# A change to a kernel

A Trainium2 kernel in Tile. Each change is traced through the code before it is run; then its result is given, and at the end why.

## The inputs

From the reference program:

~~~python
kernel_name = 'mk_macaron_d2_jaxref_r4_6c9dce'
~~~

The reference program's inputs, by name, type and shape:

~~~text
L0_attn_x: float32 [2, 2048, 256]
L0_attn_W_in: float32 [256, 512]
L0_attn_conv_w: float32 [256, 1, 3]
L0_attn_W_B: float32 [256, 16]
L0_attn_W_C: float32 [256, 16]
L0_attn_W_delta: float32 [256, 256]
L0_attn_delta_base: float32 [256]
L0_attn_W_tau: float32 [256, 256]
L0_attn_A_log: float32 [256, 16]
L0_attn_W_out: float32 [256, 256]
L0_ffn_w_gate: float32 [704, 256]
L0_ffn_w_up: float32 [704, 256]
L0_ffn_w_down: float32 [256, 704]
L1_attn_W_qkv: float32 [256, 3072]
L1_attn_W_o1: float32 [1024, 256]
L1_attn_W_o2: float32 [256, 256]
L1_attn_gamma: float32 [256]
L1_ffn_Wg: float32 [256, 16]
L1_ffn_bg: float32 [16]
L1_ffn_W1: float32 [16, 256, 1024]
L1_ffn_b1: float32 [16, 1024]
L1_ffn_W2: float32 [16, 1024, 256]
L1_ffn_b2: float32 [16, 256]
~~~

## The kernel

This version passes the check below. Parts that the changes do not touch are left out, as marked.

~~~python
from contextlib import ExitStack
import concourse.bass as bass
import concourse.tile as tile
from concourse import mybir
from concourse._compat import with_exitstack
# ... lines 6 to 15 stand in the diff
KD = D // P
W = 512
NG = B * L // W
GT = W // P
TPB = L // P
GPB = L // W
FF = 704
FFH = FF // 2
NFF = (FF + P - 1) // P
FPB = 16
FPW = KD * FF
NS = 16
NE, CAP, HID = 16, 256, 1024
NH = HID // P
HEADS, HD = 16, 64
INNER = HEADS * HD
# ... lines 32 to 34 left out
class Block:
    def __init__(self, ctx, tc, a):
        self.ctx, self.tc, self.nc, self.a = ctx, tc, tc.nc, a
        nc = self.nc
        cp = ctx.enter_context(tc.tile_pool(name="const", bufs=1))
        self.cp = cp
        self.small = ctx.enter_context(tc.tile_pool(name="small", bufs=4))
        self.ident = cp.tile([P, P], F32, name="ident")
        nc.gpsimd.memset(self.ident, 1.0)
        nc.gpsimd.affine_select(
            out=self.ident, in_=self.ident, compare_op=ALU.is_equal, fill=0.0,
            base=0, pattern=[[-1, P]], channel_multiplier=1,
# ... lines 47 to 56 stand in the diff
        for j, s in enumerate(srcs):
            st = self.small.tile([P, 6], F32, name="bst")
            nc.vector.bn_stats(st, s)
            nc.vector.bn_aggr(mv[:, j, :], st)
        ve = self.small.tile([P, n], F32, name="ve")
        nc.vector.tensor_scalar(ve, mv[:, :, 1], EPS, None, ALU.add)
        rs = self.small.tile([P, n], F32, name="rs")
        nc.gpsimd.tensor_tensor(rs, ve, self.nhalf[:, :n], ALU.pow)
        return mv, rs
    def ln_apply(self, dst, src, st, j):
        mv, rs = st
        self.nc.vector.tensor_scalar(
            dst, src, mv[:, j, 0:1], rs[:, j : j + 1], ALU.subtract, ALU.mult
        )
    def transpose(self, out, in_):
        n = in_.shape[0]
        self.nc.tensor.transpose(out, in_, self.ident[:n, :n])
    def mm(self, out, pairs):
        for i, (lhsT, rhs) in enumerate(pairs):
            self.nc.tensor.matmul(out, lhsT, rhs, start=i == 0, stop=i == len(pairs) - 1)
    def fp4(self, pool, src, n):
# ... lines 78 to 83 left out
        def new(name):
            return pool.tile([P, f], F32, name=f"{name}{f}")[:n]
        scale = self.small.tile([P, FPW // FPB], F32, name="fscale")
        amax = self.small.tile([P, FPW // FPB], F32, name="famax")
        sc, am, stt = scale[:n, :nb], amax[:n, :nb], nc.vector.scalar_tensor_tensor
        nc.vector.tensor_reduce(am, blocks(src), axis=AX.X, op=ALU.max, apply_absolute_value=True)
# ... lines 90 to 94 left out
        rec = self.small.tile([P, FPW // FPB], F32, name="frec")
        nc.vector.reciprocal(rec[:n, :nb], scale[:n, :nb])
        half = self.small.tile([P, FPW // FPB], F32, name="fhalf")
# ... lines 98 to 101 left out
        hi, lo = new("fhi"), new("flo")
# ... lines 103 to 117 left out
    def ffn_weights(self, wp):
# ... lines 119 to 122 left out
        with self.tc.tile_pool(name="fw", bufs=1) as sp, self.tc.tile_pool(
            name="fwp", bufs=4, space=PSUM
        ) as pp:
            whole = FF // P
            for name, dst in (("L0_ffn_w_gate", self.wgT), ("L0_ffn_w_up", self.wuT)):
                for r0, m, n in ((0, whole, P), (whole * P, 1, FF - whole * P)):
                    raw = sp.tile([P, whole, D], F32, name="fwraw")[:n, :m, :]
# ... lines 130 to 133 left out
                    for r in range(m):
                        ps = pp.tile([P, KD, P], F32, name="fwt")
                        for k in range(KD):
                            at = r * D + k * P
                            self.transpose(ps[:, k, :n], q[:, at : at + P])
                        at = r0 + r * P
                        nc.scalar.copy(dst[:, :, at : at + n], ps[:, :, :n])
            raw = sp.tile([P, KD, FF], F32, name="fwraw2")
# ... lines 142 to 145 left out
            for c in range(NFF):
                n = min(P, FF - c * P)
                ps = pp.tile([P, KD, P], F32, name="fwt")
                for r in range(KD):
                    at = r * FF + c * P
                    self.transpose(ps[:n, r, :], q[:, at : at + n])
                nc.scalar.copy(self.wdT[:n, c, :], ps[:n].rearrange("p r d -> p (r d)"))
    def ffn(self):
        nc = self.nc
        with self.tc.tile_pool(name="ff", bufs=3) as sp, self.tc.tile_pool(
# ... lines 156 to 166 stand in the diff
                for k in range(KD):
                    self.transpose(ps[:, k, :], xq[:, k * P : (k + 1) * P])
                xT = sp.tile([P, KD, P], F32, name="fxT")
                nc.scalar.copy(xT, ps[:, :KD, :])
                h = sp.tile([P, FF], F32, name="fh")
                for hf in range(2):
                    cols = slice(hf * FFH, (hf + 1) * FFH)
                    pg = pp.tile([P, FFH], F32, name="fpg")
# ... lines 175 to 181 left out
            def second(i, h):
                hq = self.fp4(sp, h, P)
                hT = sp.tile([P, NFF, P], F32, name="fhT")
                for c0 in range(0, NFF, GT):
                    ps = pp.tile([P, GT, P], F32, name="ftr")
                    for c in range(c0, min(NFF, c0 + GT)):
                        n = min(P, FF - c * P)
                        self.transpose(ps[:n, c - c0, :], hq[:, c * P : c * P + n])
                        if n < P:
                            nc.scalar.copy(hT[:n, c, :], ps[:n, c - c0, :])
                    whole = min(FF // P, c0 + GT)
                    nc.scalar.copy(hT[:, c0:whole, :], ps[:, : whole - c0, :])
# ... lines 194 to 202 stand in the diff
                for j in range(GT):
                    held.append(first(g * GT + j, xq[:, j * D : (j + 1) * D]))
                    if len(held) > 2:
                        second(*held.pop(0))
                xq = ahead
            for h in held:
                second(*h)
    def mamba(self):
        nc, a, tc = self.nc, self.a, self.tc
        with ExitStack() as cx:
            wp = cx.enter_context(tc.tile_pool(name="mw", bufs=1))
            bp = cx.enter_context(tc.tile_pool(name="mb", bufs=1))
            sp = cx.enter_context(tc.tile_pool(name="ms", bufs=2))
            pp = cx.enter_context(tc.tile_pool(name="mp", bufs=2, space=PSUM))
            py = cx.enter_context(tc.tile_pool(name="mpy", bufs=1, space=PSUM))
            def rows(name, n):
                t = wp.tile([P, KD, n], F32, name=f"m{name}")
                src = a[f"L0_attn_{name}"]
# ... lines 221 to 243 left out
            nc.vector.tensor_scalar(ah, am, 0.5, None, ALU.mult)
            tiny = wp.tile([P, 1], F32, name="mtiny")
            nc.vector.memset(tiny, 1e-6)
            sel = wp.tile([2 * NS, 2 * NS, P], F32, name="msel")
            nc.gpsimd.memset(sel, 1.0)
            nc.gpsimd.affine_select(
                out=sel, in_=sel, compare_op=ALU.is_equal, fill=0.0,
                base=0, pattern=[[-1, 2 * NS], [0, P]], channel_multiplier=1,
# ... lines 252 to 268 stand in the diff
                            ps,
                            [(w_in[:, k, m * P : (m + 1) * P], xT[:, k, :]) for k in range(KD)],
                        )
                        if m < KD:
                            nc.scalar.copy(raw[:, m, 1 + g * W : 1 + (g + 1) * W], ps)
                        else:
                            nc.scalar.activation(
                                gate[:, m - KD, g * W : (g + 1) * W], ps, AF.Silu
                            )
            def convolve(raw, val):
                for g in range(GPB):
                    for k in range(KD):
                        c = sp.tile([P, W], F32, name="mcv")
                        at = [raw[:, k, g * W + o : g * W + o + W] for o in range(3)]
# ... lines 283 to 319 left out
            def scan(b, g, bc, delta, dv, gate, carry):
                cols = slice(g * W, (g + 1) * W)
                ys = [py.tile([P, W], F32, name=f"my{k}") for k in range(KD)]
                for s in range(NS):
# ... lines 324 to 329 left out
                    for k in range(KD):
# ... lines 331 to 343 left out
                        nc.gpsimd.tensor_tensor(th, th, bs, ALU.mult)
                        nc.vector.tensor_tensor_scan(
                            h, ea, th, carry[:, k, one] if g else 0.0, ALU.mult, ALU.add
                        )
                        nc.gpsimd.tensor_copy(carry[:, k, one], h[:, W - 1 : W])
                        nc.vector.tensor_tensor(hc, h, pc, ALU.mult)
                        nc.tensor.matmul(ys[k], self.ident, hc, start=s == 0, stop=s == NS - 1)
                yg = sp.tile([P, KD, W], F32, name="myg", bufs=1)
# ... lines 352 to 363 stand in the diff
                val = bp.tile([P, KD, L], F32, name="mval")
                carry = bp.tile([P, KD, NS], F32, name="mcarry")
                nc.gpsimd.memset(raw[:, :, 0:1], 0.0)
                nc.gpsimd.memset(raw[:, :, L + 1 : L + 2], 0.0)
                project(b, raw, gate)
                convolve(raw, val)
                ahead = steps(0, val)
# ... lines 371 to 377 stand in the diff
            wp = cx.enter_context(tc.tile_pool(name="ew", bufs=1))
            sp = cx.enter_context(tc.tile_pool(name="es", bufs=3))
            pp = cx.enter_context(tc.tile_pool(name="ep", bufs=2, space=PSUM))
            pl = cx.enter_context(tc.tile_pool(name="epl", bufs=1, space=PSUM))
            def load(e):
                w1 = sp.tile([P, KD, HID], F32, name="ew1")
                nc.sync.dma_start(out=w1, in_=a["L1_ffn_W1"][e].rearrange("(k p) h -> p k h", p=P))
                w2 = sp.tile([P, NH, D], F32, name="ew2")
                nc.sync.dma_start(out=w2, in_=a["L1_ffn_W2"][e].rearrange("(k p) d -> p k d", p=P))
                b2 = sp.tile([P, D], F32, name="eb2")
                nc.sync.dma_start(out=b2, in_=a["L1_ffn_b2"][e].partition_broadcast(P))
                return w1, w2, b2
# ... lines 390 to 409 left out
            slots = iota("eslots", CAP, 0, 1, 0)
# ... lines 411 to 413 left out
            before = wp.tile([P, P], F32, name="ebefore")
            nc.gpsimd.memset(before, 1.0)
            nc.gpsimd.affine_select(
                out=before, in_=before, compare_op=ALU.is_gt, fill=0.0,
                base=0, pattern=[[1, P]], channel_multiplier=-1,
            )
            ones = wp.tile([P, P], F32, name="eones")
# ... lines 421 to 431 stand in the diff
                        self.transpose(ps[:, k, :], xn[:, k * P : (k + 1) * P])
                    xT = sp.tile([P, KD, P], F32, name="exT")
                    nc.scalar.copy(xT, ps)
                    self.mm(plog[:, i, :], [(xT[:, k, :], wg[:, k, :]) for k in range(KD)])
            def by_tile(t):
                return t.unsqueeze(2).to_broadcast([P, NT, NE])
            def by_expert(t):
                return t.unsqueeze(1).to_broadcast([P, NT, NE])
            def new(name, n=NE):
                return wp.tile([P, NT, n] if n else [P, NT], F32, name=name)
# ... lines 442 to 450 left out
            gate = new("egate", 0)
# ... lines 452 to 455 left out
            flat = one.rearrange("p t e -> p (t e)")
# ... lines 457 to 491 left out
            for e in range(NE):
# ... lines 493 to 495 left out
                xT = sp.tile([P, KD, CAP], F32, name="exeT")
# ... lines 497 to 514 left out
                for c in range(CAP // P):
                    ps = pp.tile([P, D], F32, name="epy")
                    self.mm(
                        ps, [(hT[:, h, c * P : (c + 1) * P], w2[:, h, :]) for h in range(NH)]
                    )
                    y = sp.tile([P, D], F32, name="ey")
                    nc.vector.tensor_tensor(y, ps, b2, ALU.add)
# ... lines 522 to 767 stand in the diff
        aps[name] = nc.dram_tensor(
            f"in_{name}", v.shape, mybir.dt.from_np(v.dtype), kind="ExternalInput"
        ).ap()
    out = nc.dram_tensor("out_x", (B * L, D), F32, kind="ExternalOutput").ap()
    with tile.TileContext(nc) as tc:
        macaron(tc, aps, out)
    r = run_bass_kernel_spmd(nc, [arrays], core_ids=[0])
    return r.results[0]["out_x"].reshape(B, L, D)
~~~

## The check

Each version is built for the chip and then run in the instruction-level simulator with its race detector on. The run must end, and the outputs must be finite and agree with the reference within bounds. A version can fail by a data race, a semaphore race, a deadlock, NaN or inf, wrong values, a read of memory that it has not written, or a refusal by the build. The simulator fills memory that was never written with NaN and refuses most reads of bytes that still belong to an earlier tile. Tile gives a tile its slot at its first write; tiles of one tag take their slots in the order in which the code first writes them, while other ready work may be reordered; a deadlock over slots is found when the kernel is built.

## Change 1, to the kernel above

~~~diff
--- before.py
+++ after.py
@@ -6,10 +6,13 @@
 F32 = mybir.dt.float32
 I32 = mybir.dt.int32
 U32 = mybir.dt.uint32
+F32R = mybir.dt.float32r
+BF16 = mybir.dt.bfloat16
 AF = mybir.ActivationFunctionType
 ALU = mybir.AluOpType
 AX = mybir.AxisListType
 PSUM = bass.MemoryType.PSUM
+DRAM = bass.MemoryType.DRAM
 P = 128
 B, L, D = 2, 2048, 256
 NT = B * L // P
@@ -47,10 +50,41 @@
         )
         self.nhalf = cp.tile([P, GT], F32, name="nhalf")
         nc.gpsimd.memset(self.nhalf, -0.5)
-        self.x = [cp.tile([P, D], F32, name=f"x{i}") for i in range(NT)]
         flat = a["L0_attn_x"].flatten_outer_dims()
-        for i in range(NT):
-            nc.sync.dma_start(out=self.x[i], in_=flat[i * P : (i + 1) * P, :])
+        self.xg = [flat[g * W : (g + 1) * W, :] for g in range(NG)]
+        self.dram = ctx.enter_context(tc.tile_pool(name="xd", bufs=1, space=DRAM))
+        self.part = 0
+    def next_x(self, out):
+        self.part += 1
+        if out is None:
+            self.xo = [self.dram.tile([W, D], F32, name=f"xd{self.part}_{g}") for g in range(NG)]
+        else:
+            self.xo = [out[g * W : (g + 1) * W, :] for g in range(NG)]
+    def load_x(self, pool, g, **kw):
+        x = pool.tile([P, GT, D], F32, name="xg", **kw)
+        self.nc.sync.dma_start(out=x, in_=self.xg[g].rearrange("(j p) d -> p j d", p=P))
+        return x
+    def store_x(self, g, x):
+        self.nc.sync.dma_start(out=self.xo[g].rearrange("(j p) d -> p j d", p=P), in_=x)
+    def move(self, out, in_):
+        self.nc.sync.dma_start(out=out.bitcast(F32), in_=in_.bitcast(F32))
+    def split(self, hi, lo, src):
+        self.nc.scalar.copy(hi, src)
+        self.nc.vector.tensor_tensor(lo, src, hi.bitcast(F32), ALU.subtract)
+    def split_weight(self, wp, sp, name, n):
+        raw = sp.tile([P, KD, n], F32, name=f"{name}raw", bufs=1)
+        self.nc.sync.dma_start(out=raw, in_=self.a[name].rearrange("(k p) n -> p k n", p=P))
+        hi = wp.tile([P, KD, n], F32R, name=f"{name}hi")
+        lo = wp.tile([P, KD, n], F32R, name=f"{name}lo")
+        self.split(hi, lo, raw)
+        return hi, lo
+    def mm3(self, out, pairs):
+        n = len(pairs)
+        for i, ((l_hi, l_lo), (r_hi, r_lo)) in enumerate(pairs):
+            for o, (l, r) in enumerate(((l_hi, r_hi), (l_hi, r_lo), (l_lo, r_hi))):
+                self.nc.tensor.matmul(
+                    out, l, r, start=i == 0 and o == 0, stop=i == n - 1 and o == 2
+                )
     def ln_stats(self, srcs):
         nc, n = self.nc, len(srcs)
         mv = self.small.tile([P, n, 2], F32, name="mv")
@@ -156,11 +190,11 @@
             name="ffp", bufs=2, space=PSUM
         ) as pp:
             def quantized(g):
-                tiles = range(g * GT, (g + 1) * GT)
-                st = self.ln_stats([self.x[i] for i in tiles])
+                xg = xgs[g] = self.load_x(sp, g)
+                st = self.ln_stats([xg[:, j, :] for j in range(GT)])
                 xn = sp.tile([P, GT, D], F32, name="fxn", bufs=2)
-                for j, i in enumerate(tiles):
-                    self.ln_apply(xn[:, j, :], self.x[i], st, j)
+                for j in range(GT):
+                    self.ln_apply(xn[:, j, :], xg[:, j, :], st, j)
                 return self.fp4(sp, xn.rearrange("p j d -> p (j d)"), P)
             def first(i, xq):
                 ps = pp.tile([P, GT, P], F32, name="ftr")
@@ -194,9 +228,11 @@
                 po = pp.tile([P, D], F32, name="fpo")
                 ks = [(c, min(P, FF - c * P)) for c in range(NFF)]
                 self.mm(po, [(hT[:n, c, :], self.wdT[:n, c, :]) for c, n in ks])
-                nc.vector.scalar_tensor_tensor(
-                    self.x[i], po, 0.5, self.x[i], ALU.mult, ALU.add
-                )
+                x = xgs[i // GT][:, i % GT, :]
+                nc.vector.scalar_tensor_tensor(x, po, 0.5, x, ALU.mult, ALU.add)
+                if i % GT == GT - 1:
+                    self.store_x(i // GT, xgs[i // GT])
+            xgs = {}
             held, xq = [], quantized(0)
             for g in range(NG):
                 ahead = quantized(g + 1) if g + 1 < NG else None
@@ -252,17 +288,17 @@
             )
             def project(b, raw, gate):
                 for g in range(GPB):
-                    tiles = range((b * GPB + g) * GT, (b * GPB + g + 1) * GT)
-                    st = self.ln_stats([self.x[i] for i in tiles])
+                    xg = xgs[g] = self.load_x(bp, b * GPB + g, bufs=GPB)
+                    st = self.ln_stats([xg[:, j, :] for j in range(GT)])
                     xT = sp.tile([P, KD, W], F32, name="mxT", bufs=1)
-                    for j, i in enumerate(tiles):
+                    for j in range(GT):
                         xn = sp.tile([P, D], F32, name="mxn")
-                        self.ln_apply(xn, self.x[i], st, j)
+                        self.ln_apply(xn, xg[:, j, :], st, j)
                         ps = pp.tile([P, KD, P], F32, name="mg")
                         for k in range(KD):
                             self.transpose(ps[:, k, :], xn[:, k * P : (k + 1) * P])
                         nc.scalar.copy(xT[:, :, j * P : (j + 1) * P], ps)
-                        nc.gpsimd.tensor_tensor(self.x[i], self.x[i], xn, ALU.add)
+                        nc.gpsimd.tensor_tensor(xg[:, j, :], xg[:, j, :], xn, ALU.add)
                     for m in range(2 * KD):
                         ps = pp.tile([P, W], F32, name="mg")
                         self.mm(
@@ -352,12 +388,14 @@
                 for k in range(KD):
                     nc.vector.tensor_tensor(yg[:, k, :], gate[:, k, cols], ys[k], ALU.mult)
                 for j in range(GT):
-                    i = (b * GPB + g) * GT + j
+                    x = xgs[g][:, j, :]
                     ps = pp.tile([P, D], F32, name="mg")
                     self.mm(
                         ps, [(yg[:, k, j * P : (j + 1) * P], w_out[:, k, :]) for k in range(KD)]
                     )
-                    nc.vector.tensor_tensor(self.x[i], self.x[i], ps, ALU.add)
+                    nc.vector.tensor_tensor(x, x, ps, ALU.add)
+                self.store_x(b * GPB + g, xgs[g])
+            xgs = {}
             for b in range(B):
                 raw = bp.tile([P, KD, L + 2], F32, name="mraw")
                 gate = bp.tile([P, KD, L], F32, name="mgate")
@@ -371,7 +409,7 @@
                 for g in range(GPB):
                     now, ahead = ahead, steps(g + 1, val) if g + 1 < GPB else None
                     scan(b, g, *now, gate, carry)
-    def moe(self, out=None):
+    def moe(self):
         nc, a, tc = self.nc, self.a, self.tc
         with ExitStack() as cx:
             dp = cx.enter_context(tc.tile_pool(name="ed", bufs=1, space=bass.MemoryType.DRAM))
@@ -421,11 +459,12 @@
             nc.gpsimd.memset(ones, 1.0)
             plog = pl.tile([P, NT, NE], F32, name="eplog")
             for g in range(NG):
-                tiles = range(g * GT, (g + 1) * GT)
-                st = self.ln_stats([self.x[i] for i in tiles])
-                for j, i in enumerate(tiles):
+                xg = self.load_x(sp, g)
+                st = self.ln_stats([xg[:, j, :] for j in range(GT)])
+                for j in range(GT):
+                    i = g * GT + j
                     xn = sp.tile([P, D], F32, name="exn")
-                    self.ln_apply(xn, self.x[i], st, j)
+                    self.ln_apply(xn, xg[:, j, :], st, j)
                     nc.sync.dma_start(out=xn_d[i * P : (i + 1) * P, :], in_=xn)
                     ps = pp.tile([P, KD, P], F32, name="eg")
                     for k in range(KD):
@@ -522,246 +561,396 @@
                     r = e * CAP + c * P
                     nc.sync.dma_start(out=y_d[r : r + P, :], in_=y)
             for i in range(NT):
+                if i % GT == 0:
+                    xg = self.load_x(sp, i // GT)
+                x = xg[:, i % GT, :]
                 y = sp.tile([P, D], F32, name="eyg")
                 nc.gpsimd.indirect_dma_start(
                     out=y, out_offset=None, in_=y_d,
                     in_offset=bass.IndirectOffsetOnAxis(ap=rowi[:, i : i + 1], axis=0),
                     bounds_check=NE * CAP - 1, oob_is_err=False,
                 )
-                nc.vector.scalar_tensor_tensor(
-                    self.x[i], y, gate[:, i : i + 1], self.x[i], ALU.mult, ALU.add
-                )
-                if out is not None:
-                    self.store(out, i)
-    def store(self, out, i):
-        self.nc.sync.dma_start(out=out[i * P : (i + 1) * P, :], in_=self.x[i])
+                nc.vector.scalar_tensor_tensor(x, y, gate[:, i : i + 1], x, ALU.mult, ALU.add)
+                if i % GT == GT - 1:
+                    self.store_x(i // GT, xg)
     def attention(self):
+        slots = 2 * HEADS // 2
+        with self.tc.tile_pool(name="ad", bufs=1, space=DRAM) as dp:
+            qk = [
+                [dp.tile([slots, P, L], F32R, name=f"aqk{b}{o}") for o in range(2)]
+                for b in range(B)
+            ]
+            vd = [dp.tile([L, HEADS, 2 * HD], F32R, name=f"avd{b}") for b in range(B)]
+            self.attn_project(qk, vd)
+            self.attn_heads(qk, vd, dp)
+    def attn_project(self, qk, vd):
         nc, a, tc = self.nc, self.a, self.tc
         wqkv = a["L1_attn_W_qkv"].rearrange("(k p) n -> p k n", p=P)
+        half = HD // 2
+        with ExitStack() as cx:
+            wp = cx.enter_context(tc.tile_pool(name="pw", bufs=1))
+            sp = cx.enter_context(tc.tile_pool(name="ps", bufs=2))
+            pq = cx.enter_context(tc.tile_pool(name="pq", bufs=4, space=PSUM))
+            pt = cx.enter_context(tc.tile_pool(name="pt", bufs=2, space=PSUM))
+            rope = wp.tile([P, TPB, 3, half], F32, name="prope")
+            nc.sync.dma_start(out=rope, in_=a["rope"].rearrange("(t p) o d -> p t o d", p=P))
+            w_hi = wp.tile([P, KD, 3 * INNER], F32R, name="pwhi")
+            w_lo = wp.tile([P, KD, 3 * INNER], F32R, name="pwlo")
+            for c in range(3 * INNER // W):
+                cols = slice(c * W, (c + 1) * W)
+                raw = sp.tile([P, KD, W], F32, name="pwraw")
+                nc.sync.dma_start(out=raw, in_=wqkv[:, :, cols])
+                self.split(w_hi[:, :, cols], w_lo[:, :, cols], raw)
+            for b in range(B):
+                for g in range(GPB):
+                    xg = self.load_x(sp, b * GPB + g)
+                    st = self.ln_stats([xg[:, j, :] for j in range(GT)])
+                    for j in range(GT):
+                        i = g * GT + j
+                        tok = slice(i * P, (i + 1) * P)
+                        xn = sp.tile([P, D], F32, name="pxn")
+                        self.ln_apply(xn, xg[:, j, :], st, j)
+                        ps = pt.tile([P, KD, P], F32, name="ptx")
+                        for k in range(KD):
+                            self.transpose(ps[:, k, :], xn[:, k * P : (k + 1) * P])
+                        x_hi = sp.tile([P, KD, P], F32R, name="pxhi")
+                        x_lo = sp.tile([P, KD, P], F32R, name="pxlo")
+                        self.split(x_hi, x_lo, ps)
+                        xs = [(x_hi[:, k, :], x_lo[:, k, :]) for k in range(KD)]
+                        t_hi = sp.tile([P, 4, GT, P], F32R, name="pthi")
+                        t_lo = sp.tile([P, 4, GT, P], F32R, name="ptlo")
+                        vt = sp.tile([P, HEADS, 2, HD], F32R, name="pvt")
+                        for c in range(3 * INNER // W):
+                            cols = slice(c * W, (c + 1) * W)
+                            ps = pq.tile([P, W], F32, name="pqkv")
+                            self.mm3(
+                                ps, [(xs[k], (w_hi[:, k, cols], w_lo[:, k, cols])) for k in range(KD)]
+                            )
+                            if c < 4:
+                                h = ps.rearrange("p (h o d) -> p h o d", o=2, d=half)
+                                def table(o, shape):
+                                    t = rope[:, i, o, :]
+                                    while len(t.shape) < len(shape):
+                                        t = t.unsqueeze(1)
+                                    return t.to_broadcast(shape)
+                                t1 = sp.tile([P, W], F32, name="pt1")
+                                t2 = sp.tile([P, W], F32, name="pt2")
+                                v1 = t1.rearrange("p (h o d) -> p h o d", o=2, d=half)
+                                v2 = t2.rearrange("p (h o d) -> p h o d", o=2, d=half)
+                                nc.vector.tensor_tensor(v1, h, table(0, h.shape), ALU.mult)
+                                for o in range(2):
+                                    nc.vector.tensor_tensor(
+                                        v2[:, :, o, :], h[:, :, 1 - o, :],
+                                        table(1 + o, [P, W // HD, half]), ALU.mult,
+                                    )
+                                nc.gpsimd.tensor_tensor(t1, t1, t2, ALU.add)
+                                pr = pt.tile([P, GT, P], F32, name="ptr")
+                                for t in range(GT):
+                                    self.transpose(pr[:, t, :], t1[:, t * P : (t + 1) * P])
+                                self.split(t_hi[:, c], t_lo[:, c], pr)
+                            else:
+                                c0 = (c - 4) * (W // HD)
+                                hs = slice(c0, c0 + W // HD)
+                                v = ps.rearrange("p (h d) -> p h d", d=HD)
+                                self.split(vt[:, hs, 1, :], vt[:, hs, 0, :], v)
+                        for o, t in enumerate((t_hi, t_lo)):
+                            self.move(
+                                out=qk[b][o].rearrange("s p t -> p s t")[:, :, tok],
+                                in_=t.rearrange("p c s t -> p (c s) t"),
+                            )
+                        self.move(
+                            out=vd[b][tok], in_=vt.rearrange("p h o d -> p h (o d)")
+                        )
+    def attn_heads(self, qk, vd, dp):
+        nc, a, tc = self.nc, self.a, self.tc
         with ExitStack() as cx:
             wp = cx.enter_context(tc.tile_pool(name="aw", bufs=1))
             sp = cx.enter_context(tc.tile_pool(name="as", bufs=2))
-            pp = cx.enter_context(tc.tile_pool(name="ap", bufs=2, space=PSUM))
-            cos = wp.tile([P, L], F32, name="acos")
-            nc.sync.dma_start(out=cos, in_=a["rope_cos"])
-            sin = wp.tile([P, L], F32, name="asin")
-            nc.sync.dma_start(out=sin, in_=a["rope_sin"])
-            wo1 = wp.tile([P, INNER // P, D], F32, name="awo1")
-            nc.sync.dma_start(out=wo1, in_=a["L1_attn_W_o1"].rearrange("(k p) n -> p k n", p=P))
-            wo2 = wp.tile([P, KD, D], F32, name="awo2")
-            nc.sync.dma_start(out=wo2, in_=a["L1_attn_W_o2"].rearrange("(k p) n -> p k n", p=P))
+            pmx = cx.enter_context(tc.tile_pool(name="apm", bufs=2, space=PSUM))
+            psc = cx.enter_context(tc.tile_pool(name="aps", bufs=3, space=PSUM))
+            po_ = cx.enter_context(tc.tile_pool(name="apo", bufs=2, space=PSUM))
+            pg = cx.enter_context(tc.tile_pool(name="apg", bufs=1, space=PSUM))
             gamma = wp.tile([P, D], F32, name="agamma")
             nc.sync.dma_start(out=gamma, in_=a["L1_attn_gamma"].partition_broadcast(P))
-            mqk = wp.tile([P, P], F32, name="amqk")
-            mkq = wp.tile([P, P], F32, name="amkq")
+            wo1 = a["L1_attn_W_o1"].rearrange("(k p) n -> p k n", p=P)
+            wo2 = self.split_weight(wp, sp, "L1_attn_W_o2", D)
+            ib = wp.tile([P, P], BF16, name="aib")
+            nc.vector.tensor_copy(ib, self.ident)
+            mqk = wp.tile([P, P], BF16, name="amqk")
+            mkq = wp.tile([P, P], BF16, name="amkq")
             for m, sign in ((mqk, 1), (mkq, -1)):
                 nc.gpsimd.memset(m, 0.0)
                 nc.gpsimd.affine_select(
                     out=m, in_=m, compare_op=ALU.is_ge, fill=NEG,
                     base=0, pattern=[[-sign, P]], channel_multiplier=sign,
                 )
-            def normed(b):
-                xT = wp.tile([P, KD, L], F32, name="axT")
-                for g in range(GPB):
-                    tiles = range((b * GPB + g) * GT, (b * GPB + g + 1) * GT)
-                    st = self.ln_stats([self.x[i] for i in tiles])
-                    for j, i in enumerate(tiles):
-                        xn = sp.tile([P, D], F32, name="axn")
-                        self.ln_apply(xn, self.x[i], st, j)
-                        ps = pp.tile([P, KD, P], F32, name="ag")
-                        for k in range(KD):
-                            self.transpose(ps[:, k, :], xn[:, k * P : (k + 1) * P])
-                        at = g * W + j * P
-                        nc.scalar.copy(xT[:, :, at : at + P], ps)
-                return xT
-            def values(xT, q):
-                wv = sp.tile([P, KD, 4 * HD], F32, name="awv")
-                c0 = 2 * INNER + q * 4 * HD
-                nc.sync.dma_start(out=wv, in_=wqkv[:, :, c0 : c0 + 4 * HD])
-                v = wp.tile([P, TPB, 2, 3, HD], F32, name="av")
-                nc.gpsimd.memset(v[:, :, :, 1, :], 1.0)
-                for j in range(TPB):
-                    ps = pp.tile([P, 2, 2, HD], F32, name="ag")
-                    self.mm(
-                        ps.rearrange("p a b d -> p (a b d)"),
-                        [(xT[:, k, j * P : (j + 1) * P], wv[:, k, :]) for k in range(KD)],
-                    )
-                    nc.vector.tensor_copy(v[:, j, :, 0, :], ps[:, :, 0, :])
-                    nc.vector.tensor_copy(v[:, j, :, 2, :], ps[:, :, 1, :])
-                return v
-            def queries_keys(xT, h):
-                w = sp.tile([P, KD, 2, HD], F32, name="awqk")
-                for o in range(2):
-                    c0 = o * INNER + h * HD
-                    nc.sync.dma_start(out=w[:, :, o, :], in_=wqkv[:, :, c0 : c0 + HD])
-                qT = sp.tile([HD + 1, L], F32, name="aqT")
-                kT = sp.tile([HD + 1, L], F32, name="akT")
-                nc.gpsimd.memset(kT[HD : HD + 1, :], 1.0)
-                for g in range(GPB):
-                    cols = slice(g * W, (g + 1) * W)
-                    ps = pp.tile([P, W], F32, name="ag")
-                    self.mm(
-                        ps,
-                        [
-                            (w[:, k, :, :].rearrange("p o d -> p (o d)"), xT[:, k, cols])
-                            for k in range(KD)
-                        ],
-                    )
-                    t1 = sp.tile([P, W], F32, name="at1")
-                    t2 = sp.tile([P, W], F32, name="at2")
-                    nc.vector.tensor_tensor(t1, ps, cos[:, cols], ALU.mult)
-                    for o in range(0, P, HD):
-                        lo, hi = slice(o, o + HD // 2), slice(o + HD // 2, o + HD)
-                        nc.vector.tensor_tensor(t2[lo], ps[hi], sin[hi, cols], ALU.mult)
-                        nc.vector.tensor_tensor(t2[hi], ps[lo], sin[lo, cols], ALU.mult)
-                    nc.vector.tensor_tensor(qT[:HD, cols], t1[:HD], t2[:HD], ALU.add)
-                    nc.vector.tensor_tensor(kT[:HD, cols], t1[HD:], t2[HD:], ALU.add)
-                return qT, kT
-            def greatest(qT, kT):
+            sets = []
+            for s in range(2):
+                q1 = wp.tile([P, L], F32R, name=f"aq1{s}")
+                q2 = wp.tile([HD + 2, L], F32R, name=f"aq2{s}")
+                k1 = wp.tile([P, L], F32R, name=f"ak1{s}")
+                k2 = wp.tile([HD + 2, L], F32R, name=f"ak2{s}")
+                v = wp.tile([P, TPB, 3, HD], F32R, name=f"av{s}")
+                nc.gpsimd.memset(k2[HD : HD + 2, :].bitcast(F32), 1.0)
+                nc.gpsimd.memset(v[:, :, 2, :].bitcast(F32), 1.0)
+                sets.append((q1, q2, k1, k2, v))
+            rd = [dp.tile([2, W], F32, name=f"ard{s}") for s in range(4)]
+            heads = [(b, h) for b in range(B) for h in range(HEADS)]
+            def load(n):
+                b, h = heads[n]
+                q1, q2, k1, k2, v = sets[n % 2]
+                row = slice(h % 2 * HD, h % 2 * HD + HD)
+                hi, lo = qk[b]
+                qs, ks = h // 2, (HEADS + h) // 2
+                ld = self.move
+                ld(out=q1[:HD], in_=hi[qs, row, :])
+                ld(out=k1[:HD], in_=hi[ks, row, :])
+                ld(out=q1[HD:], in_=lo[qs, row, :])
+                ld(out=k1[HD:], in_=hi[ks, row, :])
+                ld(out=q2[:HD], in_=hi[qs, row, :])
+                ld(out=k2[:HD], in_=lo[ks, row, :])
+                ld(
+                    out=v[:, :, :2, :].rearrange("p j o d -> p j (o d)"),
+                    in_=vd[b][:, h, :].rearrange("(j p) d -> p j d", p=P),
+                )
+            def greatest(n):
+                q1, q2, k1, _, _ = sets[n % 2]
                 mx = sp.tile([P, TPB, GPB], F32, name="amx")
                 nc.gpsimd.memset(mx, -3.0e38)
-                for i in range(TPB):
-                    q = qT[:HD, i * P : (i + 1) * P]
-                    for c in range(i // GT + 1):
-                        n = min(W, (i + 1) * P - c * W)
-                        diagonal = c == i // GT
-                        ps = pp.tile([P, W], F32, name="as1")
-                        nc.tensor.matmul(
-                            ps[:, :n], q, kT[:HD, c * W : c * W + n], start=True, stop=not diagonal
+                for g in range(GPB):
+                    for i in range(g * GT, (g + 1) * GT):
+                        for c in range(g + 1):
+                            w = min(W, (i + 1) * P - c * W)
+                            ps = pmx.tile([P, W], F32, name="apm")
+                            nc.tensor.matmul(
+                                ps[:, :w], q1[:, i * P : (i + 1) * P], k1[:, c * W : c * W + w],
+                                start=True, stop=c < g,
+                            )
+                            if c == g:
+                                nc.tensor.matmul(ps[:, w - P : w], ib, mqk, start=False, stop=True)
+                            nc.vector.reduce_max(mx[:, i, c : c + 1], ps[:, :w], axis=AX.X)
+                            yield
+                    tiles = slice(g * GT, (g + 1) * GT)
+                    neg = sp.tile([P, GT], F32, name="aneg")
+                    nc.vector.tensor_reduce(
+                        neg, mx[:, tiles, : g + 1], axis=AX.X, op=ALU.max, negate=True
+                    )
+                    parts = sp.tile([P, 2, GT], F32R, name="aparts")
+                    nc.vector.tensor_copy(parts[:, 0, :], neg)
+                    nc.vector.tensor_tensor(
+                        parts[:, 1, :], neg, parts[:, 0, :].bitcast(F32), ALU.subtract
+                    )
+                    ps = pg.tile([P, W], F32, name="apg")
+                    self.transpose(
+                        ps[: 2 * GT, :P], parts.rearrange("p o t -> p (o t)").bitcast(F32)
+                    )
+                    negT = sp.tile([2 * GT, P], F32R, name="anegT")
+                    nc.vector.tensor_copy(negT, ps[: 2 * GT, :P])
+                    for o in range(2):
+                        self.move(
+                            out=q2[HD + o : HD + o + 1, g * W : (g + 1) * W].rearrange(
+                                "o (t p) -> o t p", p=P
+                            ),
+                            in_=negT[o * GT : (o + 1) * GT, :],
                         )
-                        if diagonal:
-                            nc.tensor.matmul(
-                                ps[:, n - P : n], self.ident, mqk, start=False, stop=True
-                            )
-                        nc.vector.reduce_max(mx[:, i, c : c + 1], ps[:, :n], axis=AX.X)
-                neg = sp.tile([P, TPB], F32, name="aneg")
-                nc.vector.tensor_reduce(neg, mx, axis=AX.X, op=ALU.max, negate=True)
-                ps = pp.tile([P, P], F32, name="ag")
-                self.transpose(ps[:TPB, :], neg)
-                negT = sp.tile([TPB, P], F32, name="anegT")
-                nc.scalar.copy(negT, ps[:TPB, :])
-                nc.sync.dma_start(
-                    out=qT[HD : HD + 1, :].rearrange("o (t p) -> o t p", p=P), in_=negT
-                )
-            def attend(qT, kT, v, h, oT):
-                pair, odd = h % 4 // 2, h % 2
-                vals, sums = (slice(HD, P), slice(0, HD)) if odd else (slice(0, HD), slice(HD, P))
+            later = []
+            state = {}
+            def attend(n):
+                b, h = heads[n]
+                q1, q2, k1, k2, v = sets[n % 2]
+                odd = h % 2
+                units = [(g, j) for g in range(GPB) for j in range((g + 1) * GT)]
                 def scores(g, j):
                     off = max(0, j - g * GT) * P
-                    ps = pp.tile([P, W], F32, name="as2")
+                    cols = slice(g * W + off, (g + 1) * W)
+                    keys = slice(j * P, (j + 1) * P)
                     diagonal = j >= g * GT
+                    ps = psc.tile([P, W], F32, name="aps")
                     nc.tensor.matmul(
-                        ps[:, off:], kT[:, j * P : (j + 1) * P],
-                        qT[:, g * W + off : (g + 1) * W], start=True, stop=not diagonal,
+                        ps[:, off:], k1[:, keys], q1[:, cols], start=True, stop=False
+                    )
+                    nc.tensor.matmul(
+                        ps[:, off:], k2[:, keys], q2[:, cols], start=False, stop=not diagonal
                     )
                     if diagonal:
                         nc.tensor.matmul(
-                            ps[:, off : off + P], self.ident, mkq, start=False, stop=True
+                            ps[:, off : off + P], ib, mkq, start=False, stop=True
                         )
-                    e = sp.tile([P, W], F32, name="ae", bufs=4)
-                    nc.scalar.activation(e[:, off:], ps[:, off:], AF.Exp)
-                    return e, off
-                for g in range(GPB):
-                    n = (g + 1) * GT
-                    po = pp.tile([P, W], F32, name="ao")
-                    ahead = [scores(g, 0), scores(g, 1)]
-                    for j in range(n):
-                        e, off = ahead.pop(0)
-                        if j + 2 < n:
-                            ahead.append(scores(g, j + 2))
-                        lhsT = v[:, j, pair, odd : odd + 2, :].rearrange("p s d -> p (s d)")
-                        nc.tensor.matmul(
-                            po[:, off:], lhsT, e[:, off:], start=j == 0, stop=j == n - 1
+                    e_hi = sp.tile([P, W], F32R, name="aehi", bufs=4)
+                    e_lo = sp.tile([P, W], F32R, name="aelo", bufs=4)
+                    nc.scalar.activation(ps[:, off:], ps[:, off:], AF.Exp, scale=HD**-0.5)
+                    nc.scalar.copy(e_hi[:, off:], ps[:, off:])
+                    nc.vector.tensor_tensor(
+                        e_lo[:, off:], ps[:, off:], e_hi[:, off:].bitcast(F32), ALU.subtract
+                    )
+                    return e_hi[:, off:], e_lo[:, off:], off
+                ahead = []
+                for u, (g, j) in enumerate(units):
+                    while len(ahead) < 3 and u + len(ahead) < len(units):
+                        ahead.append(scores(*units[u + len(ahead)]))
+                    if j == 0:
+                        po = po_.tile([P, W], F32, name="apo")
+                    e_hi, e_lo, off = ahead.pop(0)
+                    v_hi = v[:, j, 1:, :].rearrange("p o d -> p (o d)")
+                    nc.tensor.matmul(po[:, off:], v_hi, e_hi, start=j == 0, stop=False)
+                    nc.tensor.matmul(po[:HD, off:], v[:, j, 0, :], e_hi, start=False, stop=False)
+                    nc.tensor.matmul(
+                        po[:, off:], v_hi, e_lo, start=False, stop=j == (g + 1) * GT - 1
+                    )
+                    if j == (g + 1) * GT - 1:
+                        if not odd and g == 0:
+                            state["u"] = sp.tile([P, L], F32, name="au")
+                        u_ = state["u"]
+                        cols = slice(g * W, (g + 1) * W)
+                        if odd:
+                            t = sp.tile([P, W], F32, name="auo")
+                        else:
+                            t = u_[:, cols]
+                        nc.scalar.copy(t, po)
+                        sm = sp.tile([P, GT], F32, name=f"asm{odd}{g}")
+                        state[odd, g] = sm
+                        nc.sync.dma_start(
+                            out=sm, in_=t[HD : HD + 1, :].rearrange("o (p t) -> o p t", t=GT)
                         )
+                        if odd:
+                            nc.sync.dma_start(out=u_[HD:, cols], in_=t[:HD, :])
+                            later.append([4, invert(state[0, g], sm, u_, b, h // 2, g)])
+                    yield
+            def invert(s0, s1, u, b, pair, g):
+                def do():
+                    r = sp.tile([P, 2, GT], F32, name="ar")
+                    for o, s in enumerate((s0, s1)):
+                        nc.vector.reciprocal(r[:, o, :], s)
+                    d = rd[g]
                     rec = sp.tile([P, W], F32, name="arec")
-                    nc.vector.reciprocal(rec[vals], po[sums])
-                    nc.vector.tensor_tensor(
-                        oT[vals, g * W : (g + 1) * W], po[vals], rec[vals], ALU.mult
-                    )
-            def project(acc, oT, pair):
-                for g in range(GPB):
+                    nc.sync.dma_start(out=d.rearrange("o (p t) -> p o t", t=GT), in_=r)
+                    for o in range(2):
+                        nc.sync.dma_start(
+                            out=rec[o * HD : (o + 1) * HD, :], in_=d[o].partition_broadcast(HD)
+                        )
+                    later.append([5, normalize(u, rec, b, pair, g)])
+                return do
+            def normalize(u, rec, b, pair, g):
+                def do():
+                    t = sp.tile([P, W], F32, name="at")
+                    nc.gpsimd.tensor_tensor(t, u[:, g * W : (g + 1) * W], rec, ALU.mult)
+                    o_hi = sp.tile([P, W], F32R, name="aohi")
+                    o_lo = sp.tile([P, W], F32R, name="aolo")
+                    nc.scalar.copy(o_hi, t)
+                    nc.gpsimd.tensor_tensor(o_lo, t, o_hi.bitcast(F32), ALU.subtract)
+                    later.append([3, project(o_hi, o_lo, b, pair, g)])
+                return do
+            def project(o_hi, o_lo, b, pair, g):
+                def do():
+                    if g == 0:
+                        raw = sp.tile([P, D], F32, name="awr")
+                        nc.sync.dma_start(out=raw, in_=wo1[:, pair, :])
+                        w_hi = sp.tile([P, D], F32R, name="awhi")
+                        w_lo = sp.tile([P, D], F32R, name="awlo")
+                        self.split(w_hi, w_lo, raw)
+                        state["w"] = w_hi, w_lo
+                        if pair == 0:
+                            state["acc"] = wp.tile([P, KD, L], F32, name="aacc")
+                    w_hi, w_lo = state["w"]
+                    acc = state["acc"]
                     cols = slice(g * W, (g + 1) * W)
                     for m in range(KD):
-                        ps = pp.tile([P, W], F32, name="ag")
-                        self.mm(ps, [(wo1[:, pair, m * P : (m + 1) * P], oT[:, cols])])
+                        ms = slice(m * P, (m + 1) * P)
+                        ps = pg.tile([P, W], F32, name="apg")
+                        self.mm3(ps, [((w_hi[:, ms], w_lo[:, ms]), (o_hi, o_lo))])
                         if pair == 0:
                             nc.vector.tensor_copy(acc[:, m, cols], ps)
                         else:
                             nc.vector.tensor_tensor(acc[:, m, cols], acc[:, m, cols], ps, ALU.add)
-            def finish(b, acc):
-                for g in range(GPB):
-                    tiles = range((b * GPB + g) * GT, (b * GPB + g + 1) * GT)
+                    if pair == HEADS // 2 - 1:
+                        later.append([2, finish(acc, b, g)])
+                return do
+            def finish(acc, b, g):
+                def do():
                     at = acc[:, :, g * W : (g + 1) * W]
-                    nc.scalar.activation(at, at, AF.Relu)
-                    outs = []
+                    a_hi = sp.tile([P, KD, W], F32R, name="aahi", bufs=1)
+                    a_lo = sp.tile([P, KD, W], F32R, name="aalo", bufs=1)
+                    nc.scalar.activation(a_hi, at, AF.Relu)
+                    nc.vector.scalar_tensor_tensor(
+                        a_lo, at, 0.0, a_hi.bitcast(F32), ALU.max, ALU.subtract
+                    )
+                    xg = self.load_x(sp, b * GPB + g, bufs=1)
+                    y = sp.tile([P, GT, D], F32, name="ay", bufs=1)
                     for j in range(GT):
-                        ps = pp.tile([P, D], F32, name="ag")
-                        self.mm(
-                            ps, [(at[:, k, j * P : (j + 1) * P], wo2[:, k, :]) for k in range(KD)]
+                        ps = pg.tile([P, W], F32, name="apg")
+                        js = slice(j * P, (j + 1) * P)
+                        self.mm3(
+                            ps[:, :D],
+                            [
+                                ((a_hi[:, k, js], a_lo[:, k, js]), (wo2[0][:, k, :], wo2[1][:, k, :]))
+                                for k in range(KD)
+                            ],
                         )
-                        y = sp.tile([P, D], F32, name="ay", bufs=GT + 1)
-                        nc.scalar.copy(y, ps)
-                        outs.append(y)
-                    st = self.ln_stats(outs)
-                    for j, i in enumerate(tiles):
-                        self.ln_apply(outs[j], outs[j], st, j)
-                        nc.gpsimd.tensor_tensor(outs[j], outs[j], gamma, ALU.mult)
-                        nc.gpsimd.tensor_tensor(self.x[i], self.x[i], outs[j], ALU.add)
-            for b in range(B):
-                xT = normed(b)
-                acc = wp.tile([P, KD, L], F32, name="aacc")
-                held = v = oT = None
-                for h in range(HEADS + 1):
-                    if h < HEADS:
-                        qT, kT = queries_keys(xT, h)
-                        greatest(qT, kT)
-                        new = qT, kT, h
-                    if held:
-                        hq, hk, hh = held
-                        if hh % 4 == 0:
-                            v = values(xT, hh // 4)
-                        if hh % 2 == 0:
-                            oT = sp.tile([P, L], F32, name="aoT")
-                        attend(hq, hk, v, hh, oT)
-                        if hh % 2:
-                            project(acc, oT, hh // 2)
-                    held = new
-                finish(b, acc)
+                        nc.scalar.copy(y[:, j, :], ps[:, :D])
+                    st = self.ln_stats([y[:, j, :] for j in range(GT)])
+                    for j in range(GT):
+                        self.ln_apply(y[:, j, :], y[:, j, :], st, j)
+                        nc.gpsimd.tensor_tensor(y[:, j, :], y[:, j, :], gamma, ALU.mult)
+                    nc.gpsimd.tensor_tensor(xg, xg, y, ALU.add)
+                    self.store_x(b * GPB + g, xg)
+                return do
+            def catch_up(step=1):
+                for item in later:
+                    item[0] -= step
+                while later and later[0][0] <= 0:
+                    later.pop(0)[1]()
+                    if step == 1:
+                        break
+            LEAD = 24
+            total = TPB // GT * (GPB + 1) * GT // 2 * len(heads)
+            per = total // len(heads)
+            def maxima():
+                for n in range(len(heads)):
+                    yield from greatest(n)
+            def attends():
+                for n in range(len(heads)):
+                    if n + 2 < len(heads):
+                        pass
+                    yield from attend(n)
+                    if n + 2 < len(heads):
+                        load(n + 2)
+            load(0)
+            load(1)
+            mxs, ats = maxima(), attends()
+            for _ in range(LEAD):
+                next(mxs)
+            for _ in ats:
+                next(mxs, None)
+                catch_up()
+            next(mxs, None)
+            while later:
+                catch_up(100)
 @with_exitstack
 def macaron(ctx: ExitStack, tc: tile.TileContext, a: dict, out: bass.AP, stages=ALL):
     blk = Block(ctx, tc, a)
-    stages = list(stages)
-    last_moe = bool(stages) and stages[-1] == "moe"
+    n = len(stages)
     with ExitStack() as wx:
         if "ffn" in stages:
             blk.ffn_weights(wx.enter_context(tc.tile_pool(name="fwt", bufs=1)))
-        while stages and stages[0] in ("ffn", "mamba"):
-            getattr(blk, stages.pop(0))()
-    while stages:
-        s = stages.pop(0)
-        if s == "moe":
-            blk.moe(out if not stages else None)
-        else:
-            blk.attention()
-    if not last_moe:
-        for i in range(NT):
-            blk.store(out, i)
+        for i, s in enumerate(stages):
+            if s not in ("ffn", "mamba"):
+                wx.close()
+            blk.next_x(out if i == n - 1 else None)
+            getattr(blk, "attention" if s == "attn" else s)()
+            blk.xg = blk.xo
 def rope_tables():
     import numpy as np
     inv = (1.0 / np.float32(10000.0) ** (np.arange(0, HD, 2, dtype=np.float32) / np.float32(HD)))
     ang = np.arange(L, dtype=np.float32)[:, None] * inv.astype(np.float32)[None, :]
-    c, s = np.cos(ang).T, np.sin(ang).T
-    cos = np.concatenate([c, c]).astype(np.float32)
-    sin = np.concatenate([s, -s]).astype(np.float32)
-    scale = np.float32(HD**-0.5)
-    return np.concatenate([cos * scale, cos]), np.concatenate([sin * scale, sin])
+    c, s = np.cos(ang).astype(np.float32), np.sin(ang).astype(np.float32)
+    return np.stack([c, -s, s], axis=1)
 def kernel(**inputs):
     import numpy as np
     import concourse.bacc as bacc
     from concourse.bass_utils import run_bass_kernel_spmd
     nc = bacc.Bacc("TRN2", target_bir_lowering=False, num_devices=1)
     given = {k: np.ascontiguousarray(v) for k, v in inputs.items()}
-    given["rope_cos"], given["rope_sin"] = rope_tables()
+    given["rope"] = rope_tables()
     arrays, aps = {}, {}
     for name, v in given.items():
         arrays[f"in_{name}"] = v
~~~

### Trace

1. Hunks in order.
 - Constants: adds F32R, BF16, DRAM.
 - Block: the 32 resident `x{i}` tiles go. `xg`/`xo` are DRAM views, pool "xd" holds `xd{part}_{g}`, and new helpers are `next_x`, `load_x`, `store_x`, `move`, `split`, `split_weight`, `mm3`.
 - ffn: tag `xg` in the 3-buffer pool, plus a store per group.
 - mamba: `xg` in `bp` with `bufs=GPB` = 4.
 - moe: `xg` in `es`, loaded twice.
 - attention: split into `attn_project` (DRAM `aqk`, `avd`) and `attn_heads` (generators, the `later` queue).
 - macaron: chains `xg` to `xo`. Rope table becomes [L,3,32].

2. Stage chaining. `blk.next_x(...)` sets `xo` before the stage, and `blk.xg = blk.xo` follows it. Does a stage read a group it has overwritten? Reads use `xg` and writes use `xo`, which have different names per `part`. Each stage stores all 8 groups. `wx.close()` may run twice; a second close of an emptied ExitStack does nothing. `moe()` lost its argument and the call passes none.

3. ffn slots. While group g is processed, `quantized(g + 1)` takes an `xg` slot. With three slots it needs that of g-2. Tile 4(g-2)+3 is popped from `held` once tile 4(g-1)+1 is appended, inside group g-1, so its `store_x` is already in the code. For g=2: xg3 needs xg0, stored after tile 5. For the last group, `for h in held` runs tiles 30 and 31, and 31%4=3 stores group 7. No slot waits on a later use.

4. mamba slots. For b=0 four loads fill four slots. For b=1, `project` loads group 4 into the slot of group 0, whose `store_x` stands at the end of `scan(0, 0, ...)`, earlier in the code. `xgs = {}` is bound before either closure is called. The Pool add uses SBUF only, and the final add has one PSUM input.

5. moe. Two rounds over tag `xg`, each load followed at once by its uses. In the second loop `xg` is stored at i%4=3 before the next load. Space falls: 32 KiB of resident x is gone and 12 KiB comes back.

6. attn_project, PSUM: `pq` 4 banks, plus `ptx` and `ptr` at 2 each, makes 8. Each tile is at most 2 KiB ([P,GT,P] fp32 is exactly 2 KiB). SBUF is about 54 KiB for `pw` and 78 KiB for `ps`, well below the limit.
 Rope: `v2[:, :, 0]` = h1·(−s) and `v2[:, :, 1]` = h0·s, matching the old table; the q scale moved to `scale=HD**-0.5` in Exp.
 Slots: c=0, t=0 holds heads 0 and 1; c=2, t=0 gives slot 8 = `(HEADS + 0) // 2`. Hence `qs` and `ks` agree.
 Values: lo goes to index 0 and hi to index 1, so `v[:, j, 1:, :]` is hi then ones.
 Each vector operation takes one PSUM input (`split` reads `src` in PSUM and `hi` in SBUF), and the Pool add of t1 and t2 is in SBUF. The Trainium skill's PSUM page permits one PSUM tensor input to VectorE and none to GpSimd, and both rules hold.

7. Casting DMAs. The Trainium skill's DMA page says a float32r destination from a float32 source casts and so needs GpSimd, while these go out on sync. `move` bitcasts both sides to F32, and every F32R transfer uses `move`. The others (`sm`, `rec`, `u_`) are F32. Legal.

8. attn_heads, PSUM: 2+3+2+1 = 8 banks. SBUF in bytes: `aw` = 1024 (gamma) + 4096 (wo2) + 768 + 90112 (two sets of 44 KiB) + 16384 (acc) = 112384. `as` comes to about 80000: e tiles 16384, au 16384, auo 4096, arec/at/aohi/aolo 16384, w tiles 6144, four 4096-byte single buffers, raw 2048, small ones about 2200. The sum is about 192400. The small pool's four printed scale tags take 5632; a few hidden ones would add 1408 each. Against about 208 KiB some 10 KiB remain.

9. Does `greatest` run on q1/k1 before the load, or `attend` read q2's maximum row before it is written? Each generator yields 4+8+12+16 = 40 times a head, and mxs leads by 24. `greatest(n+1)` begins at ats step 40n+17; `load(n+1)` ran at step 40n+1. The row for g=0 is written at mxs step 5 of a head, g=1 at 13, g=2 at 25, g=3 at 41. `attend` first calls scores of g=2 at its unit 11, when mxs has done 34; of g=3 at unit 23, with 46 done. For the first head: g=0 and g=1 rows exist after 24 steps, since step 13 passed. For head 31 the 41st step comes from `next(mxs, None)` at unit 17. All rows precede their reads in code, and Tile orders them.

10. Does `load(n+2)` or `greatest(n+2)` overwrite a set in use? `load(n + 2)` stands after `yield from attend(n)`, and `greatest(n)` ended earlier. Tile's write-after-read tracking covers the rest.

11. Score numerics. The row maximum omits the hi·lo term, but the same offset enters numerator and sum, so it cancels. `mx` is memset and reduced only over `: g + 1`. Mask signs: `mqk` keeps p−f≥0 (query p, key f), `mkq` keeps f−p≥0. The value of NEG is left out.
 `po` starts at j=0, where off=0, so 128x512 is cleared and written. Later `po[:HD, off:]` has start=False and adds. The other groups use their own banks, so no `first_mm` clears a partial sum.

12. Slots in attend. `ahead` holds three e pairs of four buffers; `aps` is drained within `scores`. `apo` is evacuated at the group end. `apg` has one bank, but every use (negT, project, finish) is evacuated before the next tile is written. No cycle.

13. `later`. Invert at +4, normalize +5, project +3, finish +2. For the odd head, groups end at units 4, 12, 24, 40; the pipeline keeps FIFO order. `state["w"]` is set at g=0 and used by g=3 about 12 units into the next pair, before the next g=0 project (over 50 units in). `aacc` for b=1 is first written after finish(b=0, g=3), which comes about 14 units into head 16. `u` has two buffers; a pair takes 80 units. Final `catch_up(100)` drains until empty, repeatedly decrementing.

14. Normalisation data. `sm[p,t]` = sums[4p+t], written back by "o (p t) -> p o t", then broadcast to 64 rows each: all 128 rows of `rec` are filled. `u_[HD:]` is overwritten by the odd head after the even `sm` read it, a tracked dependency. Relu and its lo part agree: max(at,0) − a_hi.

15. Operand legality. Every printed matmul pairs F32R with F32R, BF16 with BF16, or F32 with F32. F32R ones come from memset on an F32 bitcast; the value 1.0 is exact. Whether the builder objects to that, the Trainium skill does not say.

16. Weighing. No place gave an unwritten read, a slot cycle, overflow of banks or wrong indexing. The riskiest new access is `attend`'s read of the q2 maximum rows, closed by `LEAD = 24` with the counts of step 9. The remaining doubt is a builder rule on float32r. The forecast is that the version passes.

Verdict before the run: it passes the check (chance of passing: 77 in 100).

### Result

The version passed the check.

## Why change 1 passed

A near version read memory that it had not written, or went out of bounds:

~~~text
RuntimeError: Attempt to read data for sbuf tensor aq20_18142 (id: 3679) accessed memory that's potentially conflicting with
  - pwhi_14305 (line 597, id: 3151)
~~~

From that version to this one:

~~~diff
--- before.py
+++ after.py
@@ -902,5 +902,5 @@
                     if step == 1:
                         break
-            LEAD = 14
+            LEAD = 24
             total = TPB // GT * (GPB + 1) * GT // 2 * len(heads)
             per = total // len(heads)
~~~

The tightest new dependency is `attend` reading the maximum rows of `q2` that `greatest` fills a few generator steps ahead. The code itself fixes the order: Tile can only make a read wait for a write that is traced earlier, so `LEAD` decides the case.

`greatest` yields 4, 8, 12 and 16 times for its four groups, and moves each group's row only on the following step: steps 5, 13, 25 and 41. `attend` keeps three scores ahead, so it first reads groups 0 to 3 at its units 1, 3, 11 and 23, when `LEAD` plus 0, 2, 10 and 22 steps are done. With `LEAD = 24` that is 24, 26, 34 and 46, all sufficient; from the formula, 19 is the least that works.

With `LEAD = 14` the counts are 14, 16, 24 and 36. Group 2 misses by one step, and group 3 by five. On head 0, set 0, the two rows of `aq20` for that group still hold bytes of `pwhi`, a tile of the closed projection pool, which the message names. The message does not give the reading instruction; it is likely the `k2`/`q2` matmul of `scores(2, 0)`. On a chip that read would return stale bytes (not run).

The trace in hindsight. The forecast was right. Step 9 decided it: it posed this very read and counted 34 steps against 25 and 46 against 41, and both recount correctly. The pass settles step 15's doubt whether the builder accepts float32r operands prepared by a memset through a bitcast, and step 8's space total, which guessed at a few hidden scale tags. Step 11 left the value of `NEG` unseen; the output check covers it for these inputs.

To carry over. Where one Python generator writes rows that another reads, with a fixed lead between them, count the producer's steps to each write (a write after the last yield lands one step later) against the consumer's first read including its lookahead, for every group and not only the first.
